# A change to a kernel

A Trainium2 kernel in raw Bass. Each change is traced through the code before it is run; then its result is given, and at the end why.

## The inputs

From the reference program:

~~~python
kernel_name = 'mk_gnn_preln_d1_gnn_r8_0f360e'
_drawn_inputs = setup_inputs
def setup_inputs(seed: int=0):
    np.random.seed(seed)
    _w = jnp.asarray
    def _rec_inputs():
        import jax
        import jax.numpy as jnp
        _gk = jax.random.key(seed)
        x = -0.0009044 + 1 * jax.random.normal(jax.random.fold_in(_gk, 1), (12500, 16), jnp.float32)
        src = jax.random.randint(jax.random.fold_in(_gk, 2), (400000,), 0, 12500, jnp.int32)
        dst = jnp.minimum((12500 * jax.random.uniform(jax.random.fold_in(_gk, 3), (400000,)) ** 2.0).astype(jnp.int32), 99999)
        _o = jnp.argsort(dst, stable=True)
        src = src[_o]
        dst = dst[_o]
        edge_attr_64 = -2.32664e-05 + 0.999985 * jax.random.normal(jax.random.fold_in(_gk, 12), (400000, 64), jnp.float32)
        edge_weight1 = jax.random.uniform(jax.random.fold_in(_gk, 13), (400000, 1), jnp.float32, 0.0, 1)
        return (x, src, dst, edge_attr_64, edge_weight1)
    x, src, dst, edge_attr_64, edge_weight1 = _rec_inputs()
    def _L0_gnn_setup():
        import jax, jax.numpy as jnp
        import numpy as np
        N_NODES = 12500
        N_EDGES = 800000
        H = 16
        RF_DIM = 64
        key = jax.random.key(seed)
        ks = jax.random.split(key, 7)
        feat = jax.random.normal(ks[0], (N_NODES, H), dtype=jnp.float32)
        review_feat = jax.random.normal(ks[1], (N_EDGES, RF_DIM), dtype=jnp.float32)
        edge_w = jax.random.uniform(ks[2], (N_EDGES, 1), dtype=jnp.float32)
        src_idx = jax.random.randint(ks[3], (N_EDGES,), 0, N_NODES, dtype=jnp.int32)
        dst_idx = jax.random.randint(ks[4], (N_EDGES,), 0, N_NODES, dtype=jnp.int32)
        b1 = float(np.sqrt(6.0 / (H + H)))
        W_node = jax.random.uniform(ks[5], (H, H), minval=-b1, maxval=b1, dtype=jnp.float32)
        b2 = float(np.sqrt(6.0 / (H + RF_DIM)))
        W_review = jax.random.uniform(ks[6], (H, RF_DIM), minval=-b2, maxval=b2, dtype=jnp.float32)
        return {'feat': feat, 'review_feat': review_feat, 'edge_w': edge_w, 'src_idx': src_idx, 'dst_idx': dst_idx, 'W_node': W_node, 'W_review': W_review}
    _L0_gnn_all = _L0_gnn_setup()
    _L0_gnn_in = {k: v for k, v in _L0_gnn_all.items() if k in ('W_node', 'W_review')}
    del _L0_gnn_all
    return {'x': x, 'src': src, 'dst': dst, 'edge_attr_64': edge_attr_64, 'edge_weight1': edge_weight1, 'L0_gnn_W_node': _L0_gnn_in['W_node'], 'L0_gnn_W_review': _L0_gnn_in['W_review']}
def setup_inputs(seed=0):
    import zlib
    import numpy as np
    out = dict(_drawn_inputs(seed))
    spreads = {}
    factors = {}
    for name, (base, spread) in spreads.items():
        noise = np.random.default_rng([zlib.crc32(name.encode()), seed]).standard_normal(out[name].shape)
        drawn = base * np.exp(spread * noise) if base else spread * noise
        out[name] = jnp.asarray(drawn.astype(out[name].dtype))
    for name, factor in factors.items():
        out[name] = (out[name] * factor).astype(out[name].dtype)
    return out
~~~

## The kernel

This version passes the check below. Parts that the changes do not touch are left out, as marked.

~~~python
from contextlib import ExitStack
import concourse.bass as bass
from concourse import mybir
ALU = mybir.AluOpType
ACT = mybir.ActivationFunctionType
AX = mybir.AxisListType
F32 = mybir.dt.float32
I32 = mybir.dt.int32
F16 = mybir.dt.float16
U8 = mybir.dt.uint8
P = 128
J = 5
GROUP = J * P
WINDOW = 64
EPS = 1e-5
BANK = 512
# ... lines 17 to 19 left out
SORTED = 17
# ... lines 21 to 24 left out
STEPS = 16
# ... lines 26 to 41 left out
HOT = COLS * LISTS + 4
# ... lines 43 to 68 stand in the diff
    src: bass.AP,
    dst: bass.AP,
    edge_attr: bass.AP,
    edge_weight: bass.AP,
    w_node: bass.AP,
    w_review: bass.AP,
    out: bass.AP,
):
    N, H = x.shape
    E, R = edge_attr.shape
    F = R + H
    FS = R + 2 * H
    C = LISTS
    NP = N // C
    TILES = E // P
    NG = TILES // J
# ... lines 85 to 87 left out
    NPAD = CHUNKS * P
    assert E == C * CHUNK and TILES == (GATHERED + SORTED) * LISTS and N == C * NP
    assert N <= NPAD <= N + WINDOW and NQ == (SORTED - 1) * PER_STEPS + PER_FIRST
    h_ext = nc.dram_tensor("h_ext", (2 * NPAD, H), F32, kind="Internal").ap()
    low_dram = nc.dram_tensor("low_dram", (1, SORTED * P * LISTS + 4), F16, kind="Internal").ap()
    base_dram = nc.dram_tensor("base_dram", (2, NG), F32, kind="Internal").ap()
    BLOCK = 32
    QB = NPAD // (4 * BLOCK)
    ROUNDS = 7
    RB = QB // ROUNDS
# ... lines 98 to 100 left out
    def by_blocks(dram, sbuf, low, high):
        for q in range(4):
            end = high if q < 3 else min(high, LAST)
            first = q * QB
            yield (dram[(first + low) * BLOCK:(first + end) * BLOCK, :].rearrange("(k p) f -> p k f", p=BLOCK),
                   sbuf[q * BLOCK:(q + 1) * BLOCK, low:end, :])
        if high == QB:
            yield (dram[N - REST_ROWS:N, :], sbuf[3 * BLOCK:3 * BLOCK + REST_ROWS, LAST, :])
    with ExitStack() as ctx:
        def sb(name, shape, dt=F32):
# ... lines 111 to 119 stand in the diff
        pos_t = sb("pos_t", [P, SORTED, LISTS, 2], F16)
        digit0 = sb("digit0", [C, SORTED, P], U8)
        digit_now = sb("digit_now", [C, SORTED, P], U8)
        table = sb("table", [P, 2, CHUNKS, H], F16)
        ident = sb("ident", [P, P])
# ... lines 125 to 148 left out
        vals_s = mid[:, 0:RS * J * FS].rearrange("p (s j f) -> p s j f", s=RS, f=FS)
        sel_s = mid[:, RS * J * FS:RS * J * (FS + WINDOW)].rearrange("p (s j w) -> p s j w", s=RS, w=WINDOW)
# ... lines 151 to 155 left out
        span_row = mid[0:1, RS * J * FS:RS * J * FS + 2 * NG].rearrange("p (k g) -> p k g", k=2)
        vals_p = sb("vals_p", [P, RP, J, F])
        sel_p = sb("sel_p", [P, RP, J, WINDOW])
        hit_p = sb("hit_p", [P, RP, J, WINDOW], F16)
# ... lines 160 to 169 left out
        rel_p = sb("rel_p", [P, RP, J, 2], F16)
        own_i = sb("own_i", [P, NA], I32)
# ... lines 172 to 174 left out
        width_row = sb("width_row", [P, P])
# ... lines 176 to 183 stand in the diff
        over = sb("over", [P, 2])
        turn = sb("turn", [P, 8])
        turn_i = sb("turn_i", [1, 1], I32)
        count_p = sb("count_p", [P, 1])
        count_s = sb("count_s", [P, 1])
        h_only = sb("h_only", [P, 1])
        found = [ctx.enter_context(nc.psum_tensor(f"found{i}", [P, 2 * BANK], F32)) for i in range(2)]
        seg = [ctx.enter_context(nc.psum_tensor(f"seg{i}", [P, BANK], F32)) for i in range(2)]
        edge_h = [ctx.enter_context(nc.psum_tensor(f"edge_h{i}", [P, BANK], F32)) for i in range(2)]
        HP = J * 2 * H
        turn_bank = [found[0][:, 0:BANK], found[0][:, BANK:2 * BANK], found[1][:, 0:BANK], found[1][:, BANK:2 * BANK]]
# ... lines 195 to 202 left out
        w_in = sem("w_in")
        made = sem("made")
        zeros_made = sem("zeros_made")
# ... lines 206 to 211 stand in the diff
        h_stored = sem("h_stored")
# ... lines 213 to 221 left out
        turned = sem("turned")
        placed = sem("placed")
        low_stored = sem("low_stored")
        w_scaled = sem("w_scaled")
        w_placed = sem("w_placed")
        pass_open = sem("pass_open")
        begun_sp, begun_pool, begun_act, begun_dve, begun_pe = [sem(f"begun_{e}") for e in ("sp", "pool", "act", "dve", "pe")]
# ... lines 229 to 246 left out
        ea_s = [sem(f"ea_s{s}") for s in range(RS)]
        ea_p = [sem(f"ea_p{s}") for s in range(RP)]
        h_in = [sem(f"h_in{s}") for s in range(RP)]
        rel_s_in = sem("rel_s_in")
        rel_p_in = sem("rel_p_in")
        hit_s_in = sem("hit_s_in")
        hit_p_in = sem("hit_p_in")
        sel_s_in = sem("sel_s_in")
        sel_p_in = sem("sel_p_in")
        summed_s = sem("summed_s")
        summed_p = sem("summed_p")
        acc_step = sem("acc_step")
# ... lines 259 to 271 left out
        FIRST_WGT = len(idx_parts)
        FIRST_W = FIRST_WGT + len(tile_parts)
# ... lines 274 to 278 left out
        PART_F = H // TURNED
# ... lines 280 to 290 stand in the diff
            return edge_h[(x + 1) % 2][:, n * HP:(n + 1) * HP]
        def groups_of(slot):
            return -(-(NQ - first_in(slot)) // RP)
        def loads_of(slot):
            return groups_of(slot) + 1
# ... lines 296 to 301 left out
        def _(sp):
# ... lines 303 to 305 left out
            sp.dma_start(src_place[:, GATHERED:, :], src_tiles[:, GATHERED:, :]).then_inc(src_in, 16)
# ... lines 307 to 316 stand in the diff
            sp.wait_ge(h_done, 1)
            sp.dma_start(h_ext[0:N, :].rearrange("(p i) f -> p i f", p=C), xc).then_inc(h_stored, 16)
            sp.dma_start(h_ext[NPAD:NPAD + N, :].rearrange("(p i) f -> p i f", p=C), xc).then_inc(h_second, 16)
# ... lines 320 to 322 left out
            def load_low(u, b, slot):
                nc.sync.dma_start(low_all[:, slot, :], low_dram[:, bass.ds(u * (P * LISTS) + b * (COLS * LISTS), HOT)].to_broadcast([P, HOT])
                             ).then_inc(low_in[slot], 16)
            def load_s(u, g):
                rows = edge_attr[bass.ds((u + GATHERED) * (LISTS * P) + g * GROUP, GROUP), :]
                sp.dma_start(vals_s[:, g % RS, :, 0:R], rows.rearrange("(j e) f -> e j f", j=J)).then_inc(ea_s[g % RS], 16)
            def load_p(q, slot):
                rows = edge_attr[bass.ds(q * GROUP, GROUP), :]
                sp.dma_start(vals_p[:, slot, :, 0:R], rows.rearrange("(j e) f -> e j f", j=J)).then_inc(ea_p[slot], 16)
            end = sp.alloc_register("end_sp")
            sp.reg_mov(end, 1 << 20)
            with sp.Fori(0, end) as ps:
                sp.wait_ge(pass_open, ps + 1)
                sp.sem_inc(begun_sp, 1)
                roll = sp.value_load(turn_i[0:1, 0:1], min_val=0, max_val=ROUNDS_SRC - 1)
# ... lines 338 to 344 stand in the diff
                def low_ahead(u, x, next_u):
# ... lines 346 to 348 left out
                    if b + 2 < BLOCKS:
# ... lines 350 to 359 stand in the diff
                    if g + RS < GROUPS:
                        load_s(u, g + RS)
                    else:
                        load_s(u + 1, g + RS - GROUPS)
# ... lines 364 to 378 stand in the diff
                for dram, place in by_blocks(x, x_blocks, 0, QB):
                    sp.dma_start(place, dram).then_inc(x_again, 16)
                for step in range(STEPS):
                    for g in SUMS[step]:
                        if g + RS < GROUPS:
# ... lines 384 to 393 left out
            for slot in range(RP):
                loads = sp.snap(loops * (loads_of(slot) * 16))
                sp.wait_ge(ea_p[slot], loads)
# ... lines 397 to 405 left out
        def _(pool):
# ... lines 407 to 416 stand in the diff
            for x in range(STEPS):
                nc.gpsimd.memset(width_row[:, x * RANKS:(x + 1) * RANKS], float(WIDTH[x]))
                nc.gpsimd.memset(back_row[:, x * RANKS:(x + 1) * RANKS], float(BACK[x]))
            for k in range(BITS):
                nc.gpsimd.memset(bit_no[:, k:k + 1], 1 << k)
            nc.gpsimd.memset(turn[:], 0.0)
            nc.gpsimd.memset(count_s[:], 1.0)
            nc.gpsimd.memset(count_p[:], 1.0)
# ... lines 425 to 431 stand in the diff
            pool.reg_mov(end, 1 << 20)
            with pool.Fori(0, end) as ps:
# ... lines 434 to 441 left out
                for q in range(NQ):
                    if q >= RP:
                        pool.wait_ge(summed_p, ps * NQ + (q - RP + 1))
# ... lines 445 to 453 stand in the diff
        @block.scalar
        def _(act):
            act.wait_ge(src_in, 16)
            nc.scalar.copy(src_f[:, GATHERED * P:], src_i[:, GATHERED * P:]).then_inc(src_float, 1)
            act.wait_ge(var_done, 1)
            nc.scalar.activation(stat[:, 2, :], stat[:, 1, :], ACT.Sqrt, scale=1.0 / (SCALE * SCALE)).then_inc(std_done, 1)
            act.wait_ge(rest_in, 16)
            nc.scalar.copy(src_f[:, 0:GATHERED * P], src_i[:, 0:GATHERED * P]).then_inc(src_float, 1)
            def place(n, dest, blocks):
                act.wait_ge(turned, n + 1)
                nc.scalar.copy(dest, turn_bank[n % 4][:, 0:blocks * C].rearrange("p (k c) -> p k c", c=C)).then_inc(placed, 1)
# ... lines 465 to 468 left out
            wgt_by_chunk = wgt_t[:].rearrange("p (c k) -> p k c", c=C)
# ... lines 470 to 476 stand in the diff
                nc.scalar.copy(pos_t[:, k:k + m, :, :],
                               turn_bank[n % 4][:, 0:m * C].rearrange("p (k l) -> p k l", l=C).unsqueeze(3).to_broadcast([P, m, C, 2])).then_inc(placed, 1)
            for i, (k, m) in enumerate(rank_parts):
                place(FIRST_LOW + i, low_sb[:, k:k + m, :], m)
            act.wait_ge(placed, FIRST_REL)
# ... lines 482 to 490 left out
            nc.scalar.dma_start(span_row, base_dram.rearrange("(o k) g -> o k g", o=1)).then_inc(span_in, 16)
# ... lines 492 to 498 left out
            with act.Fori(0, end) as ps:
                def weigh(sel, hit, tile):
# ... lines 501 to 514 stand in the diff
                def place_h(u, g):
                    act.wait_ge(unsorted, ps * NSG + u * GROUPS + SUMS[step_of(g)][-1] + 1)
                    nc.scalar.copy(vals_s[:, g % RS, :, R:FS],
                                   edge_of(g).rearrange("p (q f) -> p q f", f=2 * H)).then_inc(h_placed, 1)
                def round_ranks(u):
                    for i in range(TURNED):
                        act.wait_ge(ranks_turned, ps * (TURNED * SORTED) + u * TURNED + i + 1)
# ... lines 522 to 542 stand in the diff
                            for g in SUMS[1]:
# ... lines 544 to 551 stand in the diff
                    round_ranks(t + 1)
                for step in range(STEPS):
                    if step == 0:
                        for g in SUMS[1]:
# ... lines 556 to 568 left out
        def _(dve):
            steps = [0]
            def link(ins):
                steps[0] += 1
# ... lines 573 to 578 stand in the diff
            link(nc.vector.tensor_tensor(xc, x_sb, stat[:, 1, :].unsqueeze(2).to_broadcast([C, NP, H]), ALU.subtract))
            link(nc.vector.tensor_tensor(sq, xc, xc, ALU.mult))
            link(nc.vector.tensor_reduce(stat[:, 0, :], sq, AX.X, ALU.add))
            nc.vector.tensor_scalar(stat[:, 1, :], stat[:, 0, :], 1.0 / H, EPS, ALU.mult, ALU.add).then_inc(var_done, 1)
# ... lines 583 to 590 left out
            nc.vector.scalar_tensor_tensor(out=xc, in0=xc, scalar=0.0,
                                           in1=stat[:, 3, :].unsqueeze(2).to_broadcast([C, NP, H]),
                                           op0=ALU.max, op1=ALU.mult).then_inc(h_done, 1)
            here, there = key_a, key_b
            width = 2
            while width <= P:
                away = width // 2
                while away:
# ... lines 599 to 606 left out
                    here, there = there, here
# ... lines 608 to 615 stand in the diff
            link(nc.vector.tensor_scalar(start_row, start_row, 0.0, 1.0 / 256.0 - 0.5, ALU.max, ALU.add))
            link(nc.vector.tensor_scalar(start_row, start_row, ROUNDER, None, ALU.add))
            link(nc.vector.tensor_scalar(start_row, start_row, ROUNDER, None, ALU.subtract))
            link(nc.vector.tensor_scalar(top_row[:], width_row[:], float(-NA), float(CHUNKS), ALU.mult, ALU.add))
            link(nc.vector.tensor_tensor(start_row, start_row, top_row[:], ALU.min))
            link(nc.vector.tensor_scalar(start_row, start_row, float(P), None, ALU.mult))
            dve.wait_ge(turned, FIRST_W)
# ... lines 623 to 625 left out
            nc.vector.scalar_tensor_tensor(out=key_b, in0=node, scalar=float(-P), in1=key_a, op0=ALU.mult, op1=ALU.add).then_inc(pos_done, 1)
# ... lines 627 to 635 left out
            nc.vector.scalar_tensor_tensor(out=key_a, in0=temp, scalar=float(-LOW), in1=node, op0=ALU.mult, op1=ALU.add).then_inc(low_done, 1)
            nc.vector.tensor_copy(digit0[:], temp).then_inc(digits_made, 1)
            nc.vector.tensor_scalar(digit_now[:], temp, float(ZERO), None, ALU.add).then_inc(digits_made, 1)
# ... lines 639 to 652 left out
            dve.wait_ge(placed, FIRST_REL)
            dve.wait_ge(low_in[0], 16)
            for a in range(NA):
# ... lines 656 to 662 stand in the diff
            link(nc.vector.tensor_scalar(reach[:, 1:2], reach[:, 1:2], ROUNDER, None, ALU.subtract))
            link(nc.vector.tensor_scalar(reach[:, 1:2], reach[:, 1:2], 1.0, None, ALU.add))
            dve.wait_ge(placed, TURNS)
            end = dve.alloc_register("end_dve")
            dve.reg_mov(end, 1 << 20)
            with dve.Fori(0, end) as ps:
# ... lines 669 to 678 left out
                def mark(u):
                    nc.vector.tensor_tensor(bits[:], digit_now[:, bass.ds(u, 1), :].rearrange("p o j -> p (o j)").unsqueeze(1).to_broadcast([C, BITS, P]),
                                            bit_no[:].unsqueeze(2).to_broadcast([C, BITS, P]), ALU.bitwise_and).then_inc(bits_in, 1)
                    nc.vector.tensor_tensor(valid[:], digit_now[:, bass.ds(u, 1), :].rearrange("p o j -> p (o j)"), limit[:], ALU.is_lt).then_inc(bits_in, 1)
# ... lines 683 to 702 left out
                def keep_valid(u, x):
                    dve.wait_ge(one_in, ps * (SORTED * STEPS) + u * STEPS + (x + 1))
                    nc.vector.tensor_tensor(found_h[:, x * RANKS:(x + 1) * RANKS, :], rows_of(x, 0, 1).rearrange("p j b f -> p j (b f)"),
                                            valid[:, x * RANKS:(x + 1) * RANKS].unsqueeze(2).to_broadcast([C, RANKS, H]), ALU.mult).then_inc(chosen, 1)
                def find_hits(hit, rel):
# ... lines 708 to 716 stand in the diff
                def make_perm(u, g):
                    pairs = pos_t[:, bass.ds(u, 1), g * J:(g + 1) * J, :].rearrange("p o q i -> p (o q) i")
                    nc.vector.tensor_tensor(perm[:, g % RS].rearrange("p q (e i) -> p q e i", i=2),
                                            edge_no[:].rearrange("p (e i) -> p e i", i=2).unsqueeze(1).to_broadcast([P, J, P // 2, 2]),
                                            pairs.unsqueeze(2).to_broadcast([P, J, P // 2, 2]),
                                            ALU.is_equal).then_inc(perm_in, 1)
                def add_p(q, x, before):
# ... lines 724 to 739 stand in the diff
                        dve.wait_ge(rank_top, ps * (TURNED * SORTED) + u * TURNED + i + 1)
                        fs = slice(i * PART_F, (i + 1) * PART_F)
                        nc.vector.tensor_tensor(by_rank[:, :, 1, fs], turned_ranks(i), by_rank[:, :, 0, fs], ALU.subtract).then_inc(rank_in, 1)
                added = ps * NG + 1
                mark(0)
                for step in range(STEPS):
                    if step:
                        copy_upper(0, step - 1)
# ... lines 748 to 758 stand in the diff
                copy_pair(0, STEPS - 1)
                copy_one(0, STEPS - 1)
                keep_valid(0, STEPS - 1)
                for g in SUMS[1]:
                    make_perm(0, g)
                add_p(PER_FIRST - 1, STEPS - 1, added + (PER_FIRST - 1))
                split_ranks(0)
                with dve.Fori(0, SORTED - 1) as t:
# ... lines 767 to 778 stand in the diff
                    for g in SUMS[1]:
                        hits_s(t, g)
                    mark(u)
                    for step in range(STEPS):
# ... lines 783 to 792 left out
                                make_perm(t, g)
# ... lines 794 to 801 stand in the diff
                            for g in SUMS[step + 2]:
# ... lines 803 to 813 left out
                added = ps * NG + (PER_FIRST + 1 + (SORTED - 1) * PER_PHASE)
                u = SORTED - 1
                nxt = [1]
                def after(ins):
                    nxt[0] += 1
                    ins.then_inc(next_step, 1)
                    dve.wait_ge(next_step, ps * NEXT + nxt[0])
                    dve.sem_inc(begun_dve, 1)
                for g in SUMS[1]:
                    hits_s(u, g)
                for step in range(STEPS + 1):
                    if step + 1 < STEPS:
                        for g in groups_unsorted(step + 1):
                            if g >= RS:
                                dve.wait_ge(unsorted, ps * NSG + u * GROUPS + g - RS + 1)
# ... lines 829 to 858 left out
                    if step:
                        if SUMS[step - 1]:
                            dve.wait_ge(summed_s, ps * NSG + u * GROUPS + SUMS[step - 1][-1] + 1)
# ... lines 862 to 867 left out
                    if step == STEPS - 2:
                        dve.wait_ge(hit_s_in, ps * NSG + NSG)
                        dve.wait_ge(hit_p_in, ps * NQ + NQ)
                        after(nc.vector.tensor_scalar(rel_t[:], rel_t[:], turn[:, 3:4], None, ALU.subtract))
# ... lines 872 to 878 stand in the diff
                dve.wait_ge(reach_done, ps + 1)
                dve.sem_inc(begun_dve, 1)
                dve.reg_load(end, reach_i[0:1, 0:1])
            for r in range(ROUNDS):
# ... lines 883 to 886 left out
                nc.vector.transpose(back.rearrange("p k f -> p (k f)"), result[r][:, 0:RB * BLOCK]).then_inc(back_done, 1)
                dve.wait_ge(back_done, r + 1)
                blocks = slice(r * RB, (r + 1) * RB)
                nc.vector.tensor_tensor(out_sb[:, blocks, :], back[:, :, 0:H], x_blocks[:, blocks, :],
                                        ALU.add).then_inc(out_done, 1)
        @block.tensor
        def _(pe):
            pe.wait_ge(ident_done, 1)
            turns = [0]
            def turn_blocks(tiles):
                n = turns[0]
                turns[0] += 1
                if n >= 4:
                    pe.wait_ge(placed, n - 3)
                for q, tile in enumerate(tiles):
                    last = nc.tensor.transpose(turn_bank[n % 4][:, q * C:(q + 1) * C], tile, ident[0:C, 0:C])
                last.then_inc(turned, 1)
# ... lines 904 to 907 left out
            for k, m in tile_parts:
# ... lines 909 to 915 stand in the diff
                turn_blocks([key_b[:, k + q, :] for q in range(m)])
# ... lines 917 to 919 left out
            pe.wait_ge(rel_done, 1)
# ... lines 921 to 926 stand in the diff
                def look_up(u, x, parts_left=None):
# ... lines 928 to 931 left out
                    for r in range(RANKS):
# ... lines 933 to 937 left out
                        for a in range(NA):
                            for part in range(2):
                                rows = table[:, part, first + a:first + a + NA * (WIDTH[x] - 1) + 1:NA, :]
                                last = nc.tensor.matmul(found[x % 2][:, r * P:r * P + n], hot[:, x // 2 % 2, a, col:col + P], rows,
                                                        start=(a == 0 and part == 0), stop=(a == NA - 1 and part == 1), skip_group_check=True)
                    last.then_inc(found_in, 1)
                def turn_ranks(u):
                    pe.wait_ge(chosen, ps * (SORTED * STEPS) + u * STEPS + STEPS)
                    for i in range(TURNED):
                        for f in range(PART_F):
                            last = nc.tensor.transpose(turn_bank[i][:, f * P:f * P + C], found_h[:, :, i * PART_F + f], ident[0:C, 0:C])
                        last.then_inc(ranks_turned, 1)
                def unsort(u, g):
                    pe.wait_ge(perm_in, ps * NSG + u * GROUPS + g + 1)
                    for q in range(J):
# ... lines 953 to 974 stand in the diff
                        pe.wait_ge(acc_step, before + place_s(SUMS[x - 2][-1], last) + 1)
                pe.wait_ge(pass_open, ps + 1)
# ... lines 977 to 987 stand in the diff
                    for step in range(STEPS):
                        look_up(t + 1, step, ps * (TURNED * SORTED) + t * TURNED + step * 2 if step < 2 else None)
                        if step == 0:
                            pe.wait_ge(rank_in, ps * (TURNED * SORTED) + t * TURNED + TURNED)
# ... lines 992 to 1000 stand in the diff
                pe.wait_ge(rank_in, ps * (TURNED * SORTED) + TURNED * SORTED)
                for step in range(STEPS):
                    for g in groups_unsorted(step):
                        unsort(SORTED - 1, g)
                    bank_free(ps * NG + (PER_FIRST + 1 + (SORTED - 1) * PER_PHASE), step, True)
# ... lines 1006 to 1014 left out
            pe.wait_ge(acc_step, loops * NG + 1)
            for r in range(ROUNDS):
                for q in range(4):
                    first = (q * QB + r * RB) * BLOCK
                    last = nc.tensor.matmul(result[r][q * BLOCK:(q + 1) * BLOCK, 0:RB * BLOCK], w_cols[:],
                                            acc[:, first:first + RB * BLOCK], start=True, stop=True,
                                            tile_position=(0, q * BLOCK))
                last.then_inc(product, 1)
# ... lines 1023 to 1042 left out
~~~

## The check

Each version is built for the chip and then run in the instruction-level simulator with its race detector on. The run must end, and the outputs must be finite and agree with the reference within bounds. A version can fail by a data race, a semaphore race, a deadlock, NaN or inf, wrong values, a read of memory that it has not written, or a refusal by the build. The simulator fills memory that was never written with NaN and refuses most reads of bytes that still belong to an earlier tile.

## Change 1, to the kernel above

~~~diff
--- before.py
+++ after.py
@@ -43,26 +43,28 @@
 SCALE = 8192.0
 ROUNDER = float(3 << 22)
 RS = 5
+CUT = 47
+SECOND = P // 2
+def row_of(f):
+    return f if f < CUT else f - CUT + SECOND
 RP = 6
-FIRST = 4
-FIRST0 = 8
-PER_STEPS = STEPS - FIRST
+P_STEPS = [2, 3, 4, 6, 7, 8, 9, 10, 12, 13, 14, 15]
+FIRST_STEPS = [8, 9, 10, 11, 12, 13, 14, 15]
+PER_STEPS = len(P_STEPS)
+PER_FIRST = len(FIRST_STEPS)
 SUMS = [[]] + [list(range(25 * (x - 1) // 15, 25 * x // 15)) for x in range(1, STEPS)]
 PER_PHASE = PER_STEPS + GROUPS
-PER_FIRST = STEPS - FIRST0
 assert PER_STEPS % RP == 0
-def slot_of(x):
-    return (x - FIRST) % RP
-def slot_no(q):
-    return slot_of(FIRST0 + q)
+def slot_of(q):
+    return (q - PER_FIRST) % RP
 def first_in(slot):
-    return [q for q in range(RP) if slot_no(q) == slot][0]
+    return [q for q in range(RP) if slot_of(q) == slot][0]
 def step_of(g):
     return [y for y in range(STEPS) if g in SUMS[y]][0]
 def place_p(x):
-    return x - FIRST + sum(len(SUMS[y]) for y in range(x))
+    return P_STEPS.index(x) + sum(len(SUMS[y]) for y in range(x))
 def place_s(g, last):
-    return (0 if last else max(0, step_of(g) - FIRST + 1)) + g
+    return (0 if last else sum(y <= step_of(g) for y in P_STEPS)) + g
 def bass_gnn_preln(
     nc: bass.Bass,
     x: bass.AP,
@@ -111,9 +113,8 @@
             return ctx.enter_context(nc.sbuf_tensor(name, shape, dt))
         def sem(name):
             return ctx.enter_context(nc.semaphore(name))
-        acc_raw = sb("acc", [P, N + WINDOW])
-        acc = acc_raw[0:FS, :]
-        base_row = acc_raw[FS:FS + 1, 0:NG].bitcast(I32)
+        acc = sb("acc", [row_of(FS), N + WINDOW])
+        base_row = sb("base_row", [1, NG], I32)
         rel_t = sb("rel_t", [P, TILES])
         wgt_t = sb("wgt_t", [P, TILES])
         idx_t = sb("idx_t", [P, QT], I32)
@@ -176,8 +177,8 @@
         top_row = sb("top_row", [P, P])
         zeros = sb("zeros", [P, H])
         ones = sb("ones", [P, P])
-        w_rows = sb("w_rows", [H, FS])
-        w_cols = sb("w_cols", [FS, BLOCK])
+        w_rows = sb("w_rows", [H, row_of(FS)])
+        w_cols = sb("w_cols", [row_of(FS), BLOCK])
         span = sb("span", [C, 3, J])
         reach = sb("reach", [1, 4])
         reach_i = sb("reach_i", [1, 1], I32)
@@ -206,6 +207,7 @@
         ident_zero = sem("ident_zero")
         ident_done = sem("ident_done")
         chain = sem("chain")
+        seg_zero = sem("seg_zero")
         var_done = sem("var_done")
         std_done = sem("std_done")
         h_done = sem("h_done")
@@ -280,11 +282,11 @@
         def groups_unsorted(x):
             return SUMS[x + 1] if x + 1 < STEPS else []
         def seg_p(x):
-            return seg[x % 2][0:F, 0:WINDOW]
+            return seg[x % 2][0:row_of(F), 0:WINDOW]
         def seg_s(g):
             x = step_of(g)
             n = 1 + g - SUMS[x][0]
-            return seg[x % 2][0:FS, n * WINDOW:(n + 1) * WINDOW]
+            return seg[x % 2][0:row_of(FS), n * WINDOW:(n + 1) * WINDOW]
         def edge_of(g):
             x = step_of(g)
             n = g - SUMS[x][0]
@@ -307,10 +309,11 @@
             sp.dma_start(src_place[:, 0:GATHERED, :], src_tiles[:, 0:GATHERED, :]).then_inc(rest_in, 16)
             sp.dma_start(dst_i, dst.rearrange("(c e) -> c e", c=C)).then_inc(dst_in, 16)
             sp.dma_start(wgt_f, edge_weight.rearrange("(c e) o -> c (e o)", c=C)).then_inc(wgt_in, 16)
-            sp.dma_start(w_rows[:, 0:R], w_review).then_inc(w_in, 16)
-            sp.dma_start(w_rows[:, R:F], w_node).then_inc(w_in, 16)
-            sp.dma_start(w_rows[:, F:FS], w_node).then_inc(w_in, 16)
             sp.wait_ge(zeros_made, 1)
+            sp.dma_start(w_rows[:, 0:CUT], w_review[:, 0:CUT]).then_inc(w_in, 16)
+            sp.dma_start(w_rows[:, SECOND:row_of(R)], w_review[:, CUT:R]).then_inc(w_in, 16)
+            sp.dma_start(w_rows[:, row_of(R):row_of(F)], w_node).then_inc(w_in, 16)
+            sp.dma_start(w_rows[:, row_of(F):row_of(FS)], w_node).then_inc(w_in, 16)
             for i in range(2):
                 sp.dma_start(h_ext[i * NPAD + N:(i + 1) * NPAD, :], zeros[0:NPAD - N, :]).then_inc(h_second, 16)
             sp.dma_start(low_dram[:, SORTED * P * LISTS:], zeros[0:1, 0:2].bitcast(F16)).then_inc(low_stored, 16)
@@ -338,7 +341,7 @@
                 sp.dma_start(h_rows.rearrange("p (k f) -> p k f", f=H),
                              h_ext[bass.ds(roll * (SHIFT * P), NPAD), :].rearrange("(k p) f -> p k f", p=P)).then_inc(h_back, 16)
                 for q in range(RP):
-                    load_p(q, slot_no(q))
+                    load_p(q, slot_of(q))
                 sp.wait_ge(digits_made, 2)
                 for g in range(RS):
                     load_s(0, g)
@@ -350,10 +353,10 @@
                         load_low(u, b + 2, b % 2)
                     else:
                         load_low(next_u, b + 2 - BLOCKS, b % 2)
-                def sums_p(q, x):
+                def sums_p(q, slot):
                     sp.wait_ge(summed_p, ps * NQ + q + 1)
                     sp.sem_inc(begun_sp, 1)
-                    load_p(q + RP, slot_of(x))
+                    load_p(q + RP, slot)
                 def sums_s(u, g):
                     sp.wait_ge(summed_s, ps * NSG + u * GROUPS + g + 1)
                     sp.sem_inc(begun_sp, 1)
@@ -364,15 +367,17 @@
                 for step in range(STEPS):
                     if step % 2 == 0:
                         low_ahead(0, step, 1)
-                    if step >= FIRST0:
-                        sums_p(step - FIRST0, step)
+                    if step in FIRST_STEPS:
+                        q = FIRST_STEPS.index(step)
+                        sums_p(q, slot_of(q))
                 with sp.Fori(0, SORTED - 1) as t:
                     u_next = sp.snap((t + 2) % SORTED)
                     for step in range(STEPS):
                         if step % 2 == 0:
                             low_ahead(t + 1, step, u_next)
-                        if step >= FIRST:
-                            sums_p(t * PER_STEPS + (PER_FIRST + step - FIRST), step)
+                        if step in P_STEPS:
+                            q = PER_FIRST + P_STEPS.index(step)
+                            sums_p(t * PER_STEPS + q, slot_of(q))
                         for g in SUMS[step]:
                             sums_s(t, g)
                 sp.wait_ge(ranks_turned, ps * (TURNED * SORTED) + TURNED * SORTED)
@@ -407,10 +412,11 @@
             nc.gpsimd.memset(ident[:], 0.0).then_inc(ident_zero, 1)
             nc.gpsimd.memset(h_only[:], 1.0).then_inc(ident_zero, 1)
             pool.wait_ge(ident_zero, 2)
-            nc.gpsimd.affine_select(out=h_only[:], in_=h_only[:], compare_op=ALU.is_ge, fill=0.0, base=-R,
+            nc.gpsimd.affine_select(out=h_only[:], in_=h_only[:], compare_op=ALU.is_ge, fill=0.0, base=-row_of(R),
                                     pattern=[[0, 1]], channel_multiplier=1)
             nc.gpsimd.affine_select(out=ident[:], in_=ident[:], compare_op=ALU.not_equal, fill=1.0, base=0,
                                     pattern=[[-1, P]], channel_multiplier=1).then_inc(ident_done, 1)
+            nc.gpsimd.memset(w_rows[:, CUT:SECOND], 0.0)
             nc.gpsimd.memset(zeros[:], 0.0).then_inc(zeros_made, 1)
             nc.gpsimd.iota(iota_i, pattern=[[1, P]], base=0, channel_multiplier=0).then_inc(rows_made, 1)
             nc.gpsimd.iota(own_i[:], pattern=[[P, NA]], base=0, channel_multiplier=1)
@@ -425,7 +431,7 @@
             nc.gpsimd.memset(ones[:], 1.0)
             nc.gpsimd.memset(w_cols[:], 0.0)
             nc.gpsimd.memset(turn_i[:], 0).then_inc(made, 1)
-            nc.gpsimd.memset(acc, 0.0).then_inc(acc_step, 1)
+            nc.gpsimd.memset(acc[:], 0.0).then_inc(acc_step, 1)
             pool.wait_ge(h_stored, 16)
             pool.wait_ge(placed, FIRST_WGT)
             end = pool.alloc_register("end_pool")
@@ -445,9 +451,9 @@
                         pool.sem_inc(begun_pool, 1)
                     for j in range(J):
                         pool.indirect_dma_start(
-                            vals_p[:, slot_no(q), j, R:F], None, h_ext,
+                            vals_p[:, slot_of(q), j, R:F], None, h_ext,
                             bass.IndirectOffsetOnAxis(ap=idx_t[:, q * J + j:q * J + j + 1], axis=0),
-                        ).then_inc(h_in[slot_no(q)], 16)
+                        ).then_inc(h_in[slot_of(q)], 16)
                 pool.wait_ge(reach_done, ps + 1)
                 pool.sem_inc(begun_pool, 1)
                 pool.reg_load(end, reach_i[0:1, 0:1])
@@ -470,7 +476,7 @@
             for i, (k, m) in enumerate(tile_parts):
                 place(FIRST_WGT + i, wgt_by_chunk[:, k:k + m, :], m)
             act.wait_ge(turned, FIRST_W + 1)
-            nc.scalar.copy(w_cols[:, 0:H], turn_bank[FIRST_W % 4][0:FS, 0:H]).then_inc(placed, 1)
+            nc.scalar.copy(w_cols[:, 0:H], turn_bank[FIRST_W % 4][0:row_of(FS), 0:H]).then_inc(placed, 1)
             for i, (k, m) in enumerate(rank_parts):
                 n = FIRST_POS + i
                 act.wait_ge(turned, n + 1)
@@ -501,14 +507,14 @@
                     for j in range(J):
                         last = nc.scalar.activation(sel[:, j, :], hit[:, j, :], ACT.Copy, scale=wgt_t[:, bass.ds(tile + j, 1)])
                     return last
-                def rel_of_p(q, x):
-                    nc.scalar.copy(rel_p[:, slot_of(x)], rel_t[:, bass.ds(q * J, J)].unsqueeze(2).to_broadcast([P, J, 2])).then_inc(rel_p_in, 1)
+                def rel_of_p(q, slot):
+                    nc.scalar.copy(rel_p[:, slot], rel_t[:, bass.ds(q * J, J)].unsqueeze(2).to_broadcast([P, J, 2])).then_inc(rel_p_in, 1)
                 def rel_of_s(u, g):
                     nc.scalar.copy(rel_s[:, g % RS], rel_t[:, bass.ds(u * LISTS + (QT + g * J), J)].unsqueeze(2).to_broadcast([P, J, 2])
                                    ).then_inc(rel_s_in, 1)
-                def sel_of_p(q, x):
+                def sel_of_p(q, slot):
                     act.wait_ge(hit_p_in, ps * NQ + q + 1)
-                    weigh(sel_p[:, slot_of(x)], hit_p[:, slot_of(x)], q * J).then_inc(sel_p_in, 1)
+                    weigh(sel_p[:, slot], hit_p[:, slot], q * J).then_inc(sel_p_in, 1)
                 def sel_of_s(u, g):
                     act.wait_ge(hit_s_in, ps * NSG + u * GROUPS + g + 1)
                     weigh(sel_s[:, g % RS], hit_s[:, g % RS], u * LISTS + (QT + g * J)).then_inc(sel_s_in, 1)
@@ -522,21 +528,25 @@
                         nc.scalar.copy(by_rank[:, :, 0, i * PART_F:(i + 1) * PART_F], turned_ranks(i)).then_inc(rank_top, 1)
                 act.wait_ge(pass_open, ps + 1)
                 for step in range(STEPS):
-                    if FIRST0 <= step + 3 < STEPS:
-                        rel_of_p(step + 3 - FIRST0, step + 3)
+                    if step + 3 in FIRST_STEPS:
+                        q = FIRST_STEPS.index(step + 3)
+                        rel_of_p(q, slot_of(q))
                     if step + 3 >= STEPS:
                         for g in SUMS[step + 3 - STEPS]:
                             rel_of_s(0, g)
-                    if FIRST0 <= step + 2 < STEPS:
-                        sel_of_p(step + 2 - FIRST0, step + 2)
+                    if step + 2 in FIRST_STEPS:
+                        q = FIRST_STEPS.index(step + 2)
+                        sel_of_p(q, slot_of(q))
                 round_ranks(0)
                 with act.Fori(0, SORTED - 1) as t:
                     for step in range(STEPS):
                         if step > 1:
                             for g in SUMS[step]:
                                 place_h(t, g)
-                        if FIRST <= step + 3 < STEPS:
-                            rel_of_p(t * PER_STEPS + (PER_FIRST + step + 3 - FIRST), step + 3)
+                        for x in ([2, 3] if step == 0 else [step + 3]):
+                            if x in P_STEPS:
+                                q = PER_FIRST + P_STEPS.index(x)
+                                rel_of_p(t * PER_STEPS + q, slot_of(q))
                         for g in SUMS[(step + 3) % STEPS]:
                             rel_of_s(t if step + 3 < STEPS else t + 1, g)
                         if step == 0:
@@ -544,8 +554,9 @@
                                 sel_of_s(t, g)
                             for g in SUMS[1]:
                                 place_h(t, g)
-                        if FIRST <= step + 2 < STEPS:
-                            sel_of_p(t * PER_STEPS + (PER_FIRST + step + 2 - FIRST), step + 2)
+                        if step + 2 in P_STEPS:
+                            q = PER_FIRST + P_STEPS.index(step + 2)
+                            sel_of_p(t * PER_STEPS + q, slot_of(q))
                         if step + 2 < STEPS:
                             for g in SUMS[step + 2]:
                                 sel_of_s(t, g)
@@ -573,6 +584,8 @@
                 ins.then_inc(chain, 1)
                 dve.wait_ge(chain, steps[0])
             dve.sem_inc(pass_open, 1)
+            for i in range(2):
+                nc.vector.memset(seg[i][:], 0.0).then_inc(seg_zero, 1)
             dve.wait_ge(x_in, 16)
             link(nc.vector.tensor_reduce(stat[:, 0, :], x_sb, AX.X, ALU.add))
             link(nc.vector.tensor_scalar(stat[:, 1, :], stat[:, 0, :], 1.0 / H, None, ALU.mult))
@@ -608,8 +621,8 @@
                     away //= 2
                 width *= 2
             assert here is key_a
-            dve.wait_ge(w_in, 48)
-            nc.vector.tensor_scalar(w_rows[:, R:FS], w_rows[:, R:FS], 1.0 / SCALE, None, ALU.mult).then_inc(w_scaled, 1)
+            dve.wait_ge(w_in, 64)
+            nc.vector.tensor_scalar(w_rows[:, row_of(R):], w_rows[:, row_of(R):], 1.0 / SCALE, None, ALU.mult).then_inc(w_scaled, 1)
             dve.wait_ge(made, 1)
             link(nc.vector.tensor_scalar(start_row, iota[:], 98.0 / 128.0, 49.0 / 128.0, ALU.mult, ALU.add))
             link(nc.vector.tensor_tensor(start_row, start_row, back_row, ALU.subtract))
@@ -656,7 +669,7 @@
                 last = hot_column(0, a)
             last.then_inc(hot_in, 1)
             dve.wait_ge(span_in, 16)
-            nc.vector.tensor_copy(base_row, span_row[:, 0, :])
+            nc.vector.tensor_copy(base_row[:], span_row[:, 0, :])
             link(nc.vector.tensor_reduce(reach[:, 0:1], span_row[:, 1, :], AX.X, ALU.max))
             link(nc.vector.tensor_scalar(reach[:, 1:2], reach[:, 0:1], 1.0 / WINDOW, 0.5 / WINDOW - 0.5, ALU.mult, ALU.add))
             link(nc.vector.tensor_scalar(reach[:, 1:2], reach[:, 1:2], ROUNDER, None, ALU.add))
@@ -708,9 +721,9 @@
                     return nc.vector.tensor_tensor(hit.rearrange("p j (w i) -> p j w i", i=2),
                                                    edge_no[:, 0:WINDOW].rearrange("p (w i) -> p w i", i=2).unsqueeze(1).to_broadcast([P, J, WINDOW // 2, 2]),
                                                    rel.unsqueeze(2).to_broadcast([P, J, WINDOW // 2, 2]), ALU.is_equal)
-                def hits_p(q, x):
+                def hits_p(q, slot):
                     dve.wait_ge(rel_p_in, ps * NQ + q + 1)
-                    find_hits(hit_p[:, slot_of(x)], rel_p[:, slot_of(x)]).then_inc(hit_p_in, 1)
+                    find_hits(hit_p[:, slot], rel_p[:, slot]).then_inc(hit_p_in, 1)
                 def hits_s(u, g):
                     dve.wait_ge(rel_s_in, ps * NSG + u * GROUPS + g + 1)
                     find_hits(hit_s[:, g % RS], rel_s[:, g % RS]).then_inc(hit_s_in, 1)
@@ -724,16 +737,16 @@
                     base = dve.value_load(base_row[0:1, bass.ds(q, 1)], min_val=0, max_val=N)
                     dve.wait_ge(summed_p, ps * NQ + q + 1)
                     dve.wait_ge(acc_step, before)
-                    window = acc[0:F, bass.ds(base, WINDOW)]
+                    window = acc[0:row_of(F), bass.ds(base, WINDOW)]
                     nc.vector.scalar_tensor_tensor(out=window, in0=seg_p(x),
-                                                   scalar=count_p[0:F, 0:1], in1=window, op0=ALU.mult, op1=ALU.add).then_inc(acc_step, 1)
+                                                   scalar=count_p[0:row_of(F), 0:1], in1=window, op0=ALU.mult, op1=ALU.add).then_inc(acc_step, 1)
                 def add_s(u, g, before):
                     base = dve.value_load(base_row[0:1, bass.ds(u * GROUPS + (NQ + g), 1)], min_val=0, max_val=N)
                     dve.wait_ge(summed_s, ps * NSG + u * GROUPS + SUMS[step_of(g)][-1] + 1)
                     dve.wait_ge(acc_step, before)
                     window = acc[:, bass.ds(base, WINDOW)]
                     nc.vector.scalar_tensor_tensor(out=window, in0=seg_s(g),
-                                                   scalar=count_s[0:FS, 0:1], in1=window, op0=ALU.mult, op1=ALU.add).then_inc(acc_step, 1)
+                                                   scalar=count_s[0:row_of(FS), 0:1], in1=window, op0=ALU.mult, op1=ALU.add).then_inc(acc_step, 1)
                 def split_ranks(u):
                     for i in range(TURNED):
                         dve.wait_ge(ranks_turned, ps * (TURNED * SORTED) + u * TURNED + i + 1)
@@ -748,11 +761,13 @@
                     make_hot(0, step)
                     if step:
                         copy_pair(0, step - 1)
-                        if step > FIRST0:
-                            add_p(step - 1 - FIRST0, step - 1, added + (step - 1 - FIRST0))
+                        if step - 1 in FIRST_STEPS:
+                            q = FIRST_STEPS.index(step - 1)
+                            add_p(q, step - 1, added + q)
                         copy_one(0, step - 1)
-                    if FIRST0 <= step + 2 < STEPS:
-                        hits_p(step + 2 - FIRST0, step + 2)
+                    if step + 2 in FIRST_STEPS:
+                        q = FIRST_STEPS.index(step + 2)
+                        hits_p(q, slot_of(q))
                     if step:
                         keep_valid(0, step - 1)
                 copy_upper(0, STEPS - 1)
@@ -767,12 +782,12 @@
                     added_t = dve.snap(ps * NG + t * PER_PHASE + (PER_FIRST + 1))
                     u = t + 1
                     def add_of_p(x):
-                        if x < FIRST:
+                        if x not in P_STEPS:
                             return
                         if SUMS[x]:
                             dve.wait_ge(summed_s, ps * NSG + t * GROUPS + SUMS[x][-1] + 1)
                             dve.sem_inc(begun_dve, 1)
-                        add_p(t * PER_STEPS + (PER_FIRST + x - FIRST), x, added_t + place_p(x))
+                        add_p(t * PER_STEPS + (PER_FIRST + P_STEPS.index(x)), x, added_t + place_p(x))
                     def add_of_s(x, n):
                         if n < len(SUMS[x]):
                             add_s(t, SUMS[x][n], added_t + place_s(SUMS[x][n], False))
@@ -794,8 +809,9 @@
                         if step:
                             keep_valid(u, step - 1)
                             add_of_s(step - 1, 0)
-                        if FIRST <= step + 2 < STEPS:
-                            hits_p(t * PER_STEPS + (PER_FIRST + step + 2 - FIRST), step + 2)
+                        if step + 2 in P_STEPS:
+                            q = PER_FIRST + P_STEPS.index(step + 2)
+                            hits_p(t * PER_STEPS + q, slot_of(q))
                         if step:
                             add_of_s(step - 1, 1)
                         if step + 2 < STEPS:
@@ -872,7 +888,7 @@
                 dve.wait_ge(acc_step, ps * NG + NG + 1)
                 after(nc.vector.tensor_copy(count_p[:], turn[:, 6:7]))
                 after(nc.vector.tensor_tensor(count_s[:], turn[:, 6:7], h_only[:], ALU.max))
-                after(nc.vector.tensor_scalar(base_row, base_row, turn[FS:FS + 1, 3:4], float(N), ALU.add, ALU.min))
+                after(nc.vector.tensor_scalar(base_row[:], base_row[:], turn[0:1, 3:4], float(N), ALU.add, ALU.min))
                 assert nxt[0] == NEXT, nxt
                 dve.wait_ge(x_again, ps * (16 * 5) + 16 * 5)
                 dve.sem_inc(pass_open, 1)
@@ -909,7 +925,7 @@
                 turn_blocks([wgt_f[:, (k + q) * P:(k + q + 1) * P] for q in range(m)])
             pe.wait_ge(w_scaled, 1)
             pe.wait_ge(placed, FIRST_W - 3)
-            nc.tensor.transpose(turn_bank[FIRST_W % 4][0:FS, 0:H], w_rows[:], ident[0:H, 0:H]).then_inc(turned, 1)
+            nc.tensor.transpose(turn_bank[FIRST_W % 4][0:row_of(FS), 0:H], w_rows[:], ident[0:H, 0:H]).then_inc(turned, 1)
             turns[0] += 1
             pe.wait_ge(pos_done, 1)
             for k, m in rank_parts:
@@ -921,6 +937,7 @@
             for k, m in tile_parts:
                 turn_blocks([dst_f[:, (k + q) * P:(k + q + 1) * P] for q in range(m)])
             pe.wait_ge(placed, TURNS)
+            pe.wait_ge(seg_zero, 2)
             end = pe.alloc_register("end_pe")
             pe.reg_mov(end, 1 << 20)
             with pe.Fori(0, end) as ps:
@@ -953,22 +970,23 @@
                         last = nc.tensor.matmul(edge_of(g)[:, q * 2 * H:(q + 1) * 2 * H], perm[:, g % RS, q, :],
                                                 by_rank[:, g * J + q].rearrange("p i f -> p (i f)"), start=True, stop=True)
                     last.then_inc(unsorted, 1)
-                def sum_p(q, turn_of_slot, x):
+                def sum_p(q, slot, turn_of_slot, x):
                     pe.wait_ge(sel_p_in, ps * NQ + q + 1)
-                    slot = slot_of(x)
                     pe.wait_ge(ea_p[slot], ps * (loads_of(slot) * 16) + turn_of_slot * 16 + 16)
                     pe.wait_ge(h_in[slot], ps * (groups_of(slot) * J * 16) + turn_of_slot * (J * 16) + J * 16)
                     for j in range(J):
-                        last = nc.tensor.matmul(seg_p(x), vals_p[:, slot, j, :], sel_p[:, slot_of(x), j, :],
-                                                start=(j == 0), stop=(j == J - 1))
+                        for low, high in ((0, CUT), (CUT, F)):
+                            last = nc.tensor.matmul(seg_p(x)[row_of(low):row_of(high - 1) + 1, :], vals_p[:, slot, j, low:high], sel_p[:, slot, j, :],
+                                                    start=(j == 0), stop=(j == J - 1))
                     last.then_inc(summed_p, 1)
                 def sum_s(u, g):
                     pe.wait_ge(sel_s_in, ps * NSG + u * GROUPS + g + 1)
                     pe.wait_ge(ea_s[g % RS], ps * (NSG // RS * 16) + u * (GROUPS // RS * 16) + (g // RS * 16 + 16))
                     pe.wait_ge(h_placed, ps * NSG + u * GROUPS + g + 1)
                     for j in range(J):
-                        last = nc.tensor.matmul(seg_s(g), vals_s[:, g % RS, j, :], sel_s[:, g % RS, j, :],
-                                                start=(j == 0), stop=(j == J - 1))
+                        for low, high in ((0, CUT), (CUT, FS)):
+                            last = nc.tensor.matmul(seg_s(g)[row_of(low):row_of(high - 1) + 1, :], vals_s[:, g % RS, j, low:high], sel_s[:, g % RS, j, :],
+                                                    start=(j == 0), stop=(j == J - 1))
                     last.then_inc(summed_s, 1)
                 def bank_free(before, x, last):
                     if x >= 2 and SUMS[x - 2]:
@@ -977,11 +995,11 @@
                 pe.wait_ge(table_done, ps + 1)
                 for step in range(STEPS):
                     look_up(0, step)
-                    if step - 2 >= FIRST0:
-                        pe.wait_ge(acc_step, ps * NG + (1 + step - 1 - FIRST0))
-                    if step >= FIRST0:
-                        q = step - FIRST0
-                        sum_p(q, (q - first_in(slot_of(step))) // RP, step)
+                    if step - 2 in FIRST_STEPS:
+                        pe.wait_ge(acc_step, ps * NG + (1 + FIRST_STEPS.index(step - 2) + 1))
+                    if step in FIRST_STEPS:
+                        q = FIRST_STEPS.index(step)
+                        sum_p(q, slot_of(q), (q - first_in(slot_of(q))) // RP, step)
                 turn_ranks(0)
                 with pe.Fori(0, SORTED - 1) as t:
                     added_t = pe.snap(ps * NG + t * PER_PHASE + (PER_FIRST + 1))
@@ -992,9 +1010,9 @@
                         for g in groups_unsorted(step):
                             unsort(t, g)
                         bank_free(added_t, step, False)
-                        if step >= FIRST:
-                            q = PER_FIRST + step - FIRST
-                            sum_p(t * PER_STEPS + q, t * (PER_STEPS // RP) + (q - first_in(slot_of(step))) // RP, step)
+                        if step in P_STEPS:
+                            q = PER_FIRST + P_STEPS.index(step)
+                            sum_p(t * PER_STEPS + q, slot_of(q), t * (PER_STEPS // RP) + (q - first_in(slot_of(q))) // RP, step)
                         for g in SUMS[step]:
                             sum_s(t, g)
                     turn_ranks(t + 1)
~~~

### Trace

**1. Hunks in order.**
- Constants: CUT=47, SECOND=64, `row_of`; `P_STEPS`, `FIRST_STEPS`; `slot_of(q)` replaces `slot_of(x)`; `place_p`, `place_s`.
- `acc` becomes 113 rows; `base_row` becomes its own [1, NG] buffer.
- `w_rows` is [16,113], `w_cols` [113,32]; new semaphore `seg_zero`.
- `seg_p`, `seg_s` span rows 0:97 and 0:113.
- SP: four weight DMAs after `zeros_made`; loads keyed by slot; the new step lists.
- Pool: `h_only` base, memset of `w_rows[:, 47:64]`, gather slots.
- ACT: `w_cols` copy over 113 rows; `rel_of_p`, `sel_of_p` by slot, with x=2 and 3 both handled at step 0.
- DVE: memset of both seg banks; `w_in` 64; `base_row` operands; add windows; step lists.
- PE: 113-row weight transpose, `seg_zero` wait, two matmuls per j in `sum_p` and `sum_s`, step lists.

**2. Constants.** R=64, H=16, F=80, FS=96. `row_of(64)`=81, `row_of(80)`=97, `row_of(96)`=113. `PER_STEPS`=12 and `PER_FIRST`=8 as before, so NQ=16·12+8=200, and 200+17·25=625=NG for E=400000. Old `slot_no(q)`=(q+4)%6 and new `(q-8)%6` agree. A phase advances q by 12, a multiple of RP=6, so the slot of t*12+q is that of q.

**3. Weights.** `w_rows` columns 0:47 and 64:81 take the 47 and 17 review columns, 81:97 and 97:113 take `w_node`, and Pool zeroes 47:64. Every column is written. Four DMAs give 64, and DVE waits for 64. Does the Pool memset reach the PE transpose in order? It precedes the `zeros` memset on Pool; `zeros` covers every core, so core 0 finishes `w_rows` before its share of `zeros`. `zeros_made` → SP → `w_in` → DVE `w_scaled` → PE closes the chain. The scale on `w_rows[:, 81:]` covers exactly both node copies. The transpose gives [113,16], legal in 128 partitions, and ACT copies it to a 113-row `w_cols`.

**4. Split matmul legality.** In `sum_p`, low writes partitions 0..46 (quadrants 0, 1) and high writes 64..96 (33 rows, quadrants 2, 3). In `sum_s` high writes 64..112 (49 rows). The stationary slices are [128,47], [128,33] and [128,49], matching the output heights. Start partitions 0 and 64 are column tile positions. No `tile_position` is passed; the Trainium skill takes the column from the output's start partition. Whether the builder derives it unasked is not printed.

**5. Accumulation flags.** Order: low j=0 start, high j=0 start, low j=1, and so on. Does the second start clear the first's bits? The Trainium skill's PSUM page limits the clear to one bank times the written quadrants, and calls groups in different quadrants independent. Quadrants {0,1} and {2,3} are disjoint, so low j=1 still adds. Sibling groups in other columns of the bank are finished before a new start, and only bits, not data, are cleared. The increment sits on the last high matmul; the TensorE page has matmuls complete in program order, so the low half is done too.

**6. Rows 47..63 of seg.** `add_p` reads rows 0:97, `add_s` 0:113. No matmul of `sum_p` or `sum_s` writes rows 47..63. `nc.vector.memset(seg[i][:], 0.0)` writes both full banks in fp32, with `seg_zero` reaching 2, and PE waits 2 before its loop. Earlier transposes use `found` banks only. A matmul leaves inactive partitions' data alone, so they stay 0. `acc` rows there are memset to 0 and get 0·count. In the product, w is 0 too. No NaN.

**7. h_only and counts.** `base=-81` sets ones from row 81 on: precisely the node rows 81..112. The windows use `count_p[0:97]` and `count_s[0:113]`, both within [P,1]. In `scalar_tensor_tensor` one input is PSUM, the other SBUF; all start at partition 0.

**8. base_row.** Written from `span_row` on partition 0 before the pass loop, under the same chain of waits. The update uses `turn[0:1, 3:4]`; `turn` is memset on all partitions and column 3 is also read as `turn[:, 3:4]` for `rel_t`, so partition 0 has it. Both start in quadrant 0. Growth is 2500 bytes per partition plus 68 for `w_rows`; the total cannot be formed from the printed lines.

**9. Add order.** SUMS: 1→[0], 2→[1,2], 3→[3,4], 4→[5], 5→[6,7], 6→[8,9], ..., 15→[23,24]. `place_p(2)`=0+1=1, after group 0. At step 5 there is no P: `place_s(6)`=3+6=9; `place_p(6)`=3+8=11, and the adds before it are three P and eight S, 11. Last: `place_s(24)`=12+24=36, so 37 adds per phase = `PER_PHASE`. The first part: PE at step 10 waits for 1+0+1=2, the memset and add q=0. At step 5 the skipped wait in `add_of_p` is repeated inside `add_s`.

**10. Bank reuse at new steps 2 and 3.** `bank_free` at x=2 has SUMS[0] empty, so no wait. Can `sum_p` at step 2 hit seg[0] while DVE still reads step 14 of the part before? For t=0 PE waits at step 0 for `rank_in`; `split_ranks(0)` stands after `add_p(7, 15)` on DVE. For a middle t the closing block of the phase is left out, but `sum_p` also waits for `sel_p_in`, which needs `hit_p_in` from DVE's step 0 of this phase, behind the step 14 add at DVE step 15. At x=3 `bank_free` waits for group 0's add in seg[1]. From x=4 the wait names the last S of x-2, which follows that step's P.

**11. Slots of rel, hit, sel.** ACT writes rel for x=2 and 3 at step 0, x=4..15 at steps 1..12: all twelve, in q order. sel runs at x-2, hits at DVE step x-2. Reuse pairs inside a phase: 2→9, 3→10, 4→12, 6→13, 7→14, 8→15. DVE adds the former at 3, 4, 5, 7, 8, 9 and makes hits for the latter at 7, 8, 10, 11, 12, 13, so `summed_p` was waited first. Across phases 9, 10, 12, 13, 14, 15 are added by the phase end; hits for 2, 3, 4, 6, 7, 8 come at 0, 1, 2, 4, 5, 6. rel for q follows sel for q-6 on ACT, and that sel waited for the hits. Two rels at step 0 touch slots 0 and 1, whose sels for x=9 and 10 ran at 7 and 8.

**12. Loads and deadlock.** q=8 uses slot 0, first_in 2, turn 1: the second load of slot 0, issued by SP after q=2 was summed. Pool's gather for q=8 waits `summed_p` 3. At step 0, ACT gives rel before any wait on hits of x=2; DVE's `hits_p` follows, then ACT's sel, then PE step 2. SP meets `sums_p` and `sums_s` in PE's order. No cycle appears in the printed lines.

**13. Final product.** K grows to 113 with `w_cols[:]` and `acc[:, ...]` matching; the outputs stay on their 32-row tiles.

**14. Weighing.** No certain fault is found. The riskiest new access is the DVE read of seg rows 47..63, closed by the seg memset with `pe.wait_ge(seg_zero, 2)`; next the two open groups in one bank, closed by the quadrant rule. Residual risk: SBUF space, and the builder's treatment of an output at partition 64. The forecast is a pass.

Verdict before the run: it passes the check (chance of passing: 80 in 100).

### Result

The version passed the check. It also gave the right result on a Trainium2 chip.

## Why change 1 passed

A near version deadlocked:

~~~text
DeadlockException: Deadlock detected!
simulate(): machine quiescent with 41 timeline(s) still parked — deadlock:
  core 0 I-11892: parked on SemWait { wait: SyncWait { sync_type: semaphore, id: 155, ant_name: Some("h_placed"), wait_mode: sem_ge_reg, wait_value: None, wait_reg: Some("PE_tmp_11709") }, receive_overhead_ns: 29 }
  core 0 I-1294: parked on SemWait { wait: SyncWait { sync_type: semaphore, id: 180, ant_name: Some("summed_p"), wait_mode: sem_ge_reg, wait_value: None, wait_reg: Some("Pool_tmp_1291") }, receive_overhead_ns: 8 }
[cut]
~~~

From that version to this one:

~~~diff
--- before.py
+++ after.py
@@ -544,7 +544,8 @@
                             for g in SUMS[step]:
                                 place_h(t, g)
-                        if step + 3 in P_STEPS:
-                            q = PER_FIRST + P_STEPS.index(step + 3)
-                            rel_of_p(t * PER_STEPS + q, slot_of(q))
+                        for x in ([2, 3] if step == 0 else [step + 3]):
+                            if x in P_STEPS:
+                                q = PER_FIRST + P_STEPS.index(x)
+                                rel_of_p(t * PER_STEPS + q, slot_of(q))
                         for g in SUMS[(step + 3) % STEPS]:
                             rel_of_s(t if step + 3 < STEPS else t + 1, g)
~~~

The place where it most easily broke is the scalar engine's run-ahead. `rel_of_p` runs three steps ahead, so once `P_STEPS` starts at 2, `step + 3` never yields x=2. The line `for x in ([2, 3] if step == 0 else [step + 3]):` supplies it: twelve `rel_p_in` increments per phase, in q order.

The near version lacks it. In the first pass and t=0, `rel_p_in` is 8 after the first part. Step 0 (x=3) makes it 9, step 1 (x=4) makes it 10, and step 2 adds nothing, since 5 is not in `P_STEPS`. At its step 2 the vector engine runs `hits_p` for x=4, q=10, and waits for 11. The scalar engine's step 2 stops in `sel_of_p` for the same q, waiting for `hit_p_in` 11, so it never reaches step 3, where x=6 would give the eleventh. That is the cycle.

The message prints only other waiters. Likely the `h_placed` one is PE at step 3, since `place_h` of step 3 never runs; the `summed_p` one is Pool, behind it. The deciding rule comes from the code: each `hits_p` wait needs one `rel_of_p` issued before the scalar engine blocks on that hit.

The trace in hindsight. The forecast was right. Step 11 decided the schedule by listing x=2 and 3 at step 0 and 4..15 at steps 1..12; step 12 added that the scalar engine gives rel before waiting on hits of x=2. Steps 5 and 6 closed the split sums and the never-summed rows 47..63. Step 10 stopped at a closing block left out for a middle t but found another closing chain in `sel_p_in`. Two doubts were left to unseen facts: the builder's treatment of an output at partition 64 (step 4) and the SBUF total (step 8). The passing run settles both, and the chip result agrees.

To carry over. When work is moved to earlier steps of a loop whose producer runs a fixed number of steps ahead, check that the first items still get a producer turn, and count its increments against each consumer's wait.
